# A change to a kernel

A Trainium2 kernel in Tile. Each change is traced through the code before it is run; then its result is given, and at the end why.

## The inputs

From the reference program:

~~~python
kernel_name = 'mk_cond_resid_d1_seqx_r2_855ae6'
def setup_inputs(seed: int=0):
    np.random.seed(seed)
    _w = jnp.asarray
    def _rec_inputs():
        import jax
        import jax.numpy as jnp
        _rk = jax.random.key(seed)
        x = -0.000125 + 0.9999 * jax.random.normal(jax.random.fold_in(_rk, 1), (8, 512, 1024), jnp.float32)
        _lenS = 512 - jax.random.randint(jax.random.fold_in(_rk, 7), (8,), 0, max(1, 512 // 4) + 1, jnp.int32)
        _lenS2 = 512 - jax.random.randint(jax.random.fold_in(_rk, 8), (8,), 0, max(1, 512 // 4) + 1, jnp.int32)
        cond_2048 = 7.82532e-05 + 0.0100527 * jax.random.normal(jax.random.fold_in(_rk, 11), (8, 1024), jnp.float32)
        return (x, cond_2048)
    x, cond_2048 = _rec_inputs()
    def _L0_cond_setup():
        import jax, jax.numpy as jnp
        import numpy as np
        NUM_BLOCKS = 8
        NUM_LAYERS = 4
        EPS = 1e-06
        key = jax.random.key(seed)
        ks = jax.random.split(key, 6)
        B, S, H = (4, 2048, 1024)
        inputs = jax.random.normal(ks[0], (B, S, H), dtype=jnp.float32)
        query_vectors = jax.random.normal(ks[1], (NUM_LAYERS, H), dtype=jnp.float32) * 0.01
        lim = float(np.sqrt(6.0 / (H + H)))
        Wk = jax.random.uniform(ks[2], (H, H), minval=-lim, maxval=lim, dtype=jnp.float32)
        Wo = jax.random.uniform(ks[3], (H, H), minval=-lim, maxval=lim, dtype=jnp.float32)
        rms_weight = jnp.ones((H,), dtype=jnp.float32)
        ln_gamma = jnp.ones((H,), dtype=jnp.float32)
        ln_beta = jnp.zeros((H,), dtype=jnp.float32)
        return {'inputs': inputs, 'layer_idx': 1, 'rms_weight': rms_weight, 'query_vectors': query_vectors, 'Wk': Wk, 'Wo': Wo, 'ln_gamma': ln_gamma, 'ln_beta': ln_beta}
    _L0_cond_all = _L0_cond_setup()
    _L0_cond_in = {k: v for k, v in _L0_cond_all.items() if k in ('rms_weight', 'Wk', 'Wo', 'ln_gamma', 'ln_beta')}
    del _L0_cond_all
    return {'x': x, 'cond_2048': cond_2048, 'L0_cond_rms_weight': _L0_cond_in['rms_weight'], 'L0_cond_Wk': _L0_cond_in['Wk'], 'L0_cond_Wo': _L0_cond_in['Wo'], 'L0_cond_ln_gamma': _L0_cond_in['ln_gamma'], 'L0_cond_ln_beta': _L0_cond_in['ln_beta']}
~~~

## The kernel

This version passes the check below.

~~~python
from contextlib import ExitStack
import concourse.bass as bass
import concourse.tile as tile
from concourse import mybir
from concourse._compat import with_exitstack
F32 = mybir.dt.float32
BF16 = mybir.dt.bfloat16
AF = mybir.ActivationFunctionType
ALU = mybir.AluOpType
AX = mybir.AxisListType
P = 128
EPS = 1e-6
BIG = 1e30
LAYER = 1
NBLK = 8
GROUPS = (2, 2, 4)
SLOTS = {"x": 13, "A": 2, "big": 3, "s": 2, "lt": 2, "pr": 1, "tab": 2, "blkT": 1,
         "bss": 1, "sm": 1, "sk": 1, "sum": 8, }
LOADS = "w00 w01 x00 x01 x02 x03 w02 w03 w10 w11 w12 w13"
WARM = 12
FORMS = "eyy"
STATS = "D" * 16
KINDS = "A" * 16 + "AAAD" * 4
UNITS = [[(2, "A")] * 2, [(2, "A")] * 2, [(2, "A")] * 4]
LAT = 0.15
EARLY = 0.3
ATT = (1000, 44, 60, 76)
PITCH = 2.45
class Buf:
    def __init__(self, fam, shape, dtype, name, turn=None):
        self.fam, self.shape, self.dtype, self.name, self.turn = fam, shape, dtype, name, turn
        self.users, self.slot, self.t = [], None, None
class Step:
    def __init__(self, name, eng, dur, fn, after, bufs, early, tail):
        self.name, self.eng, self.dur, self.fn = name, eng, dur, fn
        self.after, self.bufs, self.early, self.tail = list(after), list(bufs), early, tail
        self.next, self.due, self.start, self.end, self.fix, self.cap = [], 1e9, None, None, None, 1e9
class Plan:
    def __init__(self, slots):
        self.steps, self.slots = [], dict(slots)
    def add(self, name, eng, dur, fn, after=(), bufs=(), early=0.0, tail=0.0):
        s = Step(name, eng, dur, fn, [a for a in after if a is not None], bufs, early, tail)
        for a in s.after:
            a.next.append(s)
        for b in s.bufs:
            b.users.append(s)
        self.steps.append(s)
        return s
    def order(self):
        for s in reversed(self.steps):
            for n in s.next:
                s.due = min(s.due, n.due - n.dur - n.early - LAT - s.tail)
        rank = {s: min(s.due - s.dur, s.cap) if s.fix is None else s.fix for s in self.steps}
        waiting = {s: len(s.after) for s in self.steps}
        free = {e: 0.0 for e in ("PE", "ACT", "DVE", "POOL", "SP")}
        room = {f: list(range(n)) for f, n in self.slots.items()}
        left = {}
        ready = [s for s in self.steps if not waiting[s]]
        at = {s: 0.0 for s in ready}
        running, done, now = [], [], 0.0
        turns = {}
        for b in {b: None for s in self.steps for b in s.bufs}:
            if b.turn is not None:
                turns.setdefault(b.fam, []).append(b.turn)
        def fits(s):
            need = {}
            for b in s.bufs:
                if b.slot is None:
                    need[b.fam] = need.get(b.fam, 0) + 1
                    if b.turn is not None and b.turn > min(turns[b.fam]):
                        return False
            return all(len(room[f]) >= n for f, n in need.items())
        while len(done) < len(self.steps):
            for r in sorted([r for r in running if r.end + r.tail <= now + 1e-9], key=lambda r: r.end):
                running.remove(r)
                for b in r.bufs:
                    left[b] -= 1
                    if not left[b]:
                        room[b.fam].append(b.slot)
            moved = True
            while moved:
                moved = False
                for e in free:
                    if free[e] > now + 1e-9:
                        continue
                    can = [
                        s for s in ready
                        if s.eng == e and at[s] <= now + 1e-9
                        and fits(s)
                    ]
                    if not can:
                        continue
                    s = min(can, key=lambda s: rank[s])
                    for b in s.bufs:
                        if b.slot is None:
                            b.slot = room[b.fam].pop(0)
                            if b.turn is not None:
                                turns[b.fam].remove(b.turn)
                            left[b] = len(b.users)
                    ready.remove(s)
                    s.start, s.end = now, now + s.dur
                    free[e] = s.end
                    running.append(s)
                    done.append(s)
                    moved = True
                    for n in s.next:
                        waiting[n] -= 1
                        lag = 0.05 if n.eng == e and e != "SP" else LAT + s.tail
                        at[n] = max(at.get(n, 0.0), s.end + lag)
                        if not waiting[n]:
                            ready.append(n)
            later = [t for t in free.values() if t > now + 1e-9] + [at[s] for s in ready if at[s] > now + 1e-9]
            later += [r.end + r.tail for r in running if r.end + r.tail > now + 1e-9]
            if not later:
                assert len(done) == len(self.steps), [s.name for s in ready][:20]
                break
            now = min(later)
        return done
@with_exitstack
def block_attn_resid_kernel(
    ctx: ExitStack,
    tc: tile.TileContext,
    x: bass.AP,
    cond: bass.AP,
    rms_w: bass.AP,
    wk: bass.AP,
    wo: bass.AP,
    gamma: bass.AP,
    beta: bass.AP,
    out: bass.AP,
):
    nc = tc.nc
    B, S, H = x.shape
    HC = H // P
    QU = H // 4
    HF = QU // 2
    RT = 2
    VEC = 2
    assert sum(GROUPS) == B
    const = ctx.enter_context(tc.tile_pool(name="const", bufs=1))
    flow = ctx.enter_context(tc.tile_pool(name="flow", bufs=1))
    ps = ctx.enter_context(tc.tile_pool(name="ps", bufs=1, space=bass.MemoryType.PSUM))
    ctx.enter_context(tc.manual_schedule())
    plan = Plan(SLOTS)
    def flat(t):
        return t.rearrange("p a b -> p (a b)")
    def buf(fam, shape, name, dtype=F32, turn=None):
        return Buf(fam, shape, dtype, name, turn)
    def T(b):
        if b.t is None:
            pool = ps if b.fam in ("big", "s") else flow
            b.t = pool.tile(b.shape, b.dtype, tag=f"{b.fam}_{b.slot}", name=b.name)
        return b.t
    def fixed(shape, name, dtype=F32):
        return const.tile(shape, dtype, tag=name, name=name)
    xf = x.rearrange("b s h -> (b s) h")
    of = out.rearrange("b s h -> (b s) h")
    groups, at = [], 0
    for n, g in enumerate(GROUPS):
        lo, hi = at * S, (at + g) * S
        groups.append(dict(
            n=n, g=g, rows=4 * g, first=4 * at,
            x_v=xf[lo:hi].rearrange("(p t r) h -> t p r h", p=P, r=RT),
            out_v=of[lo:hi].rearrange("(p t r) h -> t p r h", p=P, r=RT),
        ))
        at += g
    sizes = sorted(set(GROUPS))
    GR, BR = 30, 31
    ident = fixed([P, P], "ident")
    diag4 = fixed([P, 32], "diag4")
    gbq = fixed([P, QU], "gbq")
    qw = fixed([P, QU], "qw")
    gam = fixed([P, H], "gam")
    junk = fixed([P, H], "junk", BF16)
    eps_t = fixed([P, 1], "eps_t")
    half_t = fixed([P, 4 * RT], "half_t")
    dots = [G for G in groups if FORMS[G["n"]] == "e"]
    gamq = {g == 4: fixed([P, QU], f"gamq{g}") for g in {G["g"] for G in dots}}
    own = {g: fixed([P, g], f"own{g}") for g in {G["g"] for G in dots}}
    for G in dots:
        G["xs"] = fixed([P, G["rows"], 4], f"xs{G['n']}")
        G["pst"] = fixed([P, 2], f"pst{G['n']}")
    bnt = fixed([P, 2, 6], "bnt")
    junkd = fixed([P, H], "junkd", BF16)
    pickgb = fixed([P, 2, P], "pickgb") if 4 in sizes else None
    b_v = Buf("A", [P, 4, QU], F32, "wq")
    b_w = Buf("A", [P, 6, P], F32, "wide")
    wq = lambda i: T(b_v)[:, i, :]
    blk = {g: fixed([P, 32], f"blk{g}") for g in sizes}
    direct = sorted({G["g"] for G in groups if not G["n"] or G in dots})
    spread = {g: fixed([P, 4, P], f"spread{g}") for g in direct}
    band = {g: fixed([P, P], f"band{g}") for g in sorted({G["g"] for G in groups[1:] if G not in dots})}
    pick = {g: fixed([P, 2, P], f"pick{g}") for g in sizes}
    far = {g: fixed([P, 32], f"far{g}") for g in sizes}
    stat = {
        k: [fixed([P, RT, 2, 32], f"stat{k[0]}{k[1]}_{i}") for i in range(2)]
        for k in sorted({(FORMS[G["n"]], G["g"]) for G in groups})
    }
    wkT = fixed([P, HC, H], "wkT")
    woT = fixed([P, HC, H], "woT")
    pool = nc.gpsimd
    def keep(v, pattern, base, mult, op=ALU.is_ge, fill=0.0):
        pool.affine_select(out=v, in_=v, pattern=pattern, compare_op=op, fill=fill, base=base, channel_multiplier=mult)
    def within(v, steps, base, width, fill=0.0):
        keep(v, steps, base, 1, fill=fill)
        keep(v, [[-s, n] for s, n in steps], width - 1 - base, -1, fill=fill)
    def spots(v, pattern, base, fill=1.0):
        keep(v, pattern, base, 1, ALU.not_equal, fill)
    def c_first():
        pool.memset(T(b_v), 0.0)
        pool.memset(gbq, 0.0)
        pool.memset(ident, 0.0)
        spots(ident, [[-1, P]], 0)
    def c_blk(g):
        pool.memset(blk[g], 1.0)
        within(blk[g], [[-16 // g, 32]], 0, 16 // g)
    def c_small():
        pool.memset(eps_t, EPS)
        pool.memset(half_t, -0.5)
        pool.memset(diag4, 0.0)
        for j in range(4):
            spots(diag4, [[-1, 32]], -32 * j)
        pool.memset(T(b_w), 0.0)
        for i, base in ((4, 0), (5, -GR)):
            spots(T(b_w)[:, i, :].rearrange("p (j m) -> p j m", j=4), [[-32, 4], [0, 32]], base)
        spots(T(b_w)[:, 0:4, :], [[-32, 4], [0, P]], -GR)
    def c_far(g):
        pool.memset(far[g], 0.0)
        for j in range(4):
            lo = far[g][32 * j : 32 * j + 32, : NBLK * g].rearrange("p (b n) -> p b n", n=NBLK)
            within(lo, [[-8, g], [0, NBLK]], 0, 8, fill=-BIG)
    def c_spread(g):
        pool.memset(spread[g], 1.0)
        within(spread[g].rearrange("p j (m i) -> p j m i", m=g), [[-32, 4], [-8, g], [0, P // g]], 0, 8)
    def c_band(g):
        pool.memset(band[g], 0.0)
        for h in range(2):
            lo = band[g][32 * h : 32 * h + 32].rearrange("p (m i) -> p m i", m=g)
            spots(lo, [[-1, g], [0, P // g]], -VEC)
    def c_pick(g):
        pool.memset(pick[g], 0.0)
        for k in range(2):
            v = pick[g][:, k, :].rearrange("p (r i m) -> p r i m", r=2, i=2)
            u = v[:, :, :, VEC : VEC + g]
            pool.memset(u, 1.0)
            within(u, [[0, 2], [-64, 2], [-8, g]], -32 * k, 8)
            if g == 4:
                pool.memset(pickgb[:, k, :], 0.0)
                v = pickgb[:, k, :].rearrange("p (r i m) -> p r i m", r=2, i=2)
            spots(v[:, :, :, 0:1], [[0, 2], [-64, 2], [0, 1]], -32 * k - GR, fill=-1.0 / H)
            spots(v[:, :, :, 1:2], [[0, 2], [-64, 2], [0, 1]], -32 * k - BR)
    def c_stat(form, g):
        if form == "e":
            pool.memset(own[g], 1.0)
            within(own[g], [[-(P // g), g]], 0, P // g)
        for t in stat[form, g]:
            pool.memset(t, 0.0)
            pool.memset(t[:, :, :, 1:2], 1.0)
            if form == "y":
                v = t[:, :, :, VEC : VEC + g]
                pool.memset(v, -1.0)
                within(v, [[0, RT], [0, 2], [-(P // g), g]], 0, P // g)
    first = plan.add("c_first", "POOL", 1.0, c_first, bufs=[b_v])
    c_b = {g: plan.add(f"c_blk{g}", "POOL", 0.5, lambda g=g: c_blk(g)) for g in sizes}
    small = plan.add("c_small", "POOL", 3.0, c_small, bufs=[b_w])
    c_f = {g: plan.add(f"c_far{g}", "POOL", 1.5, lambda g=g: c_far(g)) for g in sizes}
    c_p = {g: plan.add(f"c_pick{g}", "POOL", 1.5, lambda g=g: c_pick(g)) for g in sizes}
    c_sp = {g: plan.add(f"c_spread{g}", "POOL", 2.0, lambda g=g: c_spread(g)) for g in spread}
    c_bd = {g: plan.add(f"c_band{g}", "POOL", 0.6, lambda g=g: c_band(g)) for g in band}
    c_st = {k: plan.add(f"c_stat{k[0]}{k[1]}", "POOL", 1.2, lambda k=k: c_stat(*k)) for k in stat}
    def quarters(v):
        return v.rearrange("(j k) -> j k", j=4)
    def rows(t, k):
        return t.rearrange("(j m) c -> m j c", m=32)[k]
    def load_vectors():
        nc.scalar.dma_start(out=rows(wq(0), 0), in_=quarters(cond[LAYER]))
        nc.scalar.dma_start(out=rows(wq(1), 0), in_=quarters(rms_w))
        nc.scalar.dma_start(out=rows(gbq, GR), in_=quarters(gamma))
        nc.scalar.dma_start(out=rows(gbq, BR), in_=quarters(beta))
        nc.scalar.preload_act_table_set("natural_log_exp_and_others")
    vec = plan.add("vec", "ACT", 3.0, load_vectors, [first], [b_v], tail=2.0)
    rate = 2.45
    stage, xt = {}, {}
    loads = [(c[0], int(c[1]), int(c[2])) for c in LOADS.split()]
    loads += [("x", G["n"], t) for G in groups[1:] for t in range(G["rows"] // RT)]
    prev = None
    for kind, n, t in loads:
        b = buf("x", [P, RT, H], f"{kind}{n}_{t}")
        if kind == "w":
            src = (wk, wo)[n].rearrange("(q r f p) h -> f q p r h", q=2, r=2, f=2, p=P)[t // 2, t % 2]
        else:
            src = groups[n]["x_v"][t]
        prev = plan.add(
            f"ld_{kind}{n}_{t}", "SP", rate + (3.6 if prev is None else 0), lambda b=b, src=src: nc.sync.dma_start(out=T(b), in_=src),
            [], [b], tail=1.8,
        )
        prev.fix = len(xt) + len(stage) - 1000
        (stage if kind == "w" else xt)[n, t] = (b, prev)
    qb = plan.add("qrow", "DVE", 0.45, lambda: nc.vector.tensor_tensor(wq(2), wq(0), wq(1), ALU.mult), [vec], [b_v])
    b_q = buf("s", [P, QU], "pq")
    s = plan.add("pq", "PE", 0.7, lambda: nc.tensor.matmul(T(b_q), T(b_w)[:, 4, :], wq(2), start=True, stop=True), [qb, small], [b_q, b_v, b_w])
    qw_ok = plan.add("qw", "DVE", 0.4, lambda: nc.vector.tensor_copy(qw, T(b_q)), [s], [b_q])
    b_g = buf("big", [P, 4, QU], "pgam")
    def spread_gamma():
        for j in range(4):
            nc.tensor.matmul(T(b_g)[:, j, :], T(b_w)[:, j, :], gbq, start=True, stop=True)
    s = plan.add("pgam", "PE", 2.6, spread_gamma, [vec, small], [b_g, b_w])
    gam_ok = plan.add("gam", "ACT", 1.05, lambda: nc.scalar.copy(gam, flat(T(b_g))), [s], [b_g])
    b_h = buf("s", [P, QU], "pgq")
    s = plan.add("pgq", "PE", 0.7, lambda: nc.tensor.matmul(T(b_h), T(b_w)[:, 5, :], gbq, start=True, stop=True), [vec, small], [b_h, b_w])
    gamq_ok = {}
    for k in gamq:
        gamq_ok[k] = plan.add(f"gamq{k}", "ACT", 0.4, lambda k=k: nc.scalar.copy(gamq[k], T(b_h)), [s], [b_h])
    if False in gamq:
        def gamq_ends():
            for j in range(4):
                keep(gamq[False][32 * j : 32 * j + 32, :], [[0, QU]], GR - 1, -1, fill=1.0)
        gamq_ok[False] = plan.add("gamq1", "POOL", 1.6, gamq_ends, [gamq_ok[False]])
    b_u = buf("big", [P, 4, P], "unread")
    def warm():
        for i in range(WARM):
            nc.tensor.matmul(T(b_u)[:, i % 4, :], ident, ident, start=True, stop=True)
    if WARM:
        plan.add("warm", "PE", 4.6, warm, [first], [b_u])
    turned = {}
    def turn(which, s):
        sb, ld = stage[which, s]
        wT = (wkT, woT)[which].rearrange("p c (q f k) -> p c q f k", q=4, f=2)
        parts = []
        for h4 in range(2):
            pt = buf("big", [P, 4, RT * P], f"pt{which}_{s}_{h4}")
            def go(h4=h4, pt=pt):
                for c in range(4):
                    for r in range(RT):
                        nc.tensor.transpose(
                            T(pt)[:, c, r * P : (r + 1) * P], T(sb)[:, r, bass.ts(4 * h4 + c, P)], ident
                        )
            def evac(h4=h4, pt=pt):
                dst = wT[:, 4 * h4 : 4 * h4 + 4, 2 * (s % 2) : 2 * (s % 2) + 2, s // 2, :]
                src = T(pt).rearrange("p c (r k) -> p c r k", r=RT)
                (nc.scalar.copy if h4 == 0 else nc.vector.tensor_copy)(dst, src)
            a = plan.add(f"tr{which}_{s}_{h4}", "PE", 1.04, go, [ld, first], [sb, pt])
            parts.append(plan.add(
                f"ev{which}_{s}_{h4}", ("ACT", "DVE")[h4], (1.0, 1.2)[h4], evac, [a], [pt]
            ))
        turned[which, s] = parts
    for which in range(2):
        for s in range(4):
            turn(which, s)
    wk_ok = [p for s in range(4) for p in turned[0, s]]
    y_done = {}
    def attention(G):
        n, g, early = G["n"], G["g"], 2.0
        NB = NBLK * g
        def add(*a, **k):
            st = plan.add(*a, early=EARLY, **k)
            st.cap = ATT[n]
            return st
        bs = buf("s", [P, QU], f"bs{n}")
        nt = G["rows"] // RT
        last = groups[n - 1]["pc_ok"] if n else None
        for t in range(nt):
            xb, ld = xt[n, t]
            def sums(t=t, xb=xb):
                for r in range(RT):
                    for j in range(4):
                        nc.tensor.matmul(
                            T(bs)[32 * j : 32 * j + 32, :], blk[g], T(xb)[:, r, bass.ts(j, QU)],
                            start=(t == 0 and r == 0), stop=(t == nt - 1 and r == RT - 1),
                        )
            last = add(f"bs{n}_{t}", "PE", 1.05, sums, [ld, c_b[g], last], [bs, xb])
        bss = buf("bss", [P, QU], f"bss{n}")
        a = add(f"bss{n}", "ACT", 0.4, lambda: nc.scalar.copy(T(bss), T(bs)), [last], [bs, bss])
        pblk = buf("s", [P, 2, P], f"pblk{n}")
        def to_columns():
            for c in range(2):
                nc.tensor.transpose(T(pblk)[:, c, :], T(bss)[:, bass.ts(c, P)], ident)
        a = add(f"pblk{n}", "PE", 0.42, to_columns, [a, first], [pblk, bss])
        blkT = buf("blkT", [P, 2, 4, 32], f"blkT{n}")
        cols = add(
            f"blkT{n}", "DVE", 0.45,
            lambda: nc.vector.tensor_copy(T(blkT).rearrange("p c j m -> p (c j m)"), flat(T(pblk))), [a], [pblk, blkT],
        )
        def product(dst, wT, qs, lo, hi, cs=(0, HC)):
            for c in range(*cs):
                for j in qs:
                    nc.tensor.matmul(
                        dst[32 * j : 32 * j + 32, lo:hi], T(blkT)[:, c % 2, c // 2, :],
                        wT[:, c, j * QU + lo : j * QU + hi], start=(c == 0), stop=(c == HC - 1),
                    )
        keys = buf("s", [P, QU], f"keys{n}")
        parts = ((0, HF, (0, HC), (0, 1)), (HF, QU, (0, HC), (2, 3)))
        if n:
            parts = [(0, QU, (2 * i, 2 * i + 2), range(4)) for i in range(4)]
        k = None
        for i, (lo, hi, cs, need) in enumerate(parts):
            k = add(
                f"keys{n}_{i}", "PE", 3.88 / len(parts),
                lambda lo=lo, hi=hi, cs=cs: product(T(keys), wkT, range(4), lo, hi, cs),
                [cols, k, *(p for s in need for p in turned[0, s])], [keys, blkT],
            )
        sm = buf("sm", [P, 68], f"sm{n}")
        sk = buf("sk", [P, 2], f"sk{n}")
        ss = lambda: T(sm)[:, 0:1]
        rk = lambda: T(sm)[:, 1 : 1 + NB]
        lv = lambda: T(sm)[:, 33 : 33 + NB]
        wc = lambda: T(sk)[:, 1:2]
        a1 = add(
            f"kss{n}", "ACT", 0.6,
            lambda: nc.scalar.activation(junk[:, :QU], T(keys), AF.Square, accum_out=ss()), [k], [keys, sm],
        )
        a2 = add(
            f"kq{n}", "DVE", 0.55,
            lambda: nc.vector.scalar_tensor_tensor(
                junkd[:, :QU], T(keys), 1.0, qw, ALU.mult, ALU.mult, accum_out=T(sk)[:, 0:1]
            ), [k, qw_ok], [keys, sk],
        )
        pc = buf("s", [P, 4, 32], f"pc{n}")
        row = lambda i: T(pc)[:, i, :NB]
        one = lambda i: T(pc)[:, 3, i : i + 1]
        def over_partitions():
            nc.tensor.matmul(row(0), ss().to_broadcast([P, P]), diag4[:, :NB], start=True, stop=True)
            nc.tensor.matmul(row(1), T(sk)[:, 0:1].to_broadcast([P, P]), diag4[:, :NB], start=True, stop=False)
            nc.tensor.matmul(row(1), ident, far[g][:, :NB], start=False, stop=True)
        pc_ok = add(f"pc{n}", "PE", 0.82, over_partitions, [a1, a2, small, c_f[g]], [pc, sm, sk])
        G["pc_ok"] = pc_ok
        def rms():
            nc.scalar.activation(lv(), row(0), AF.Ln, bias=eps_t, scale=1.0 / H)
            nc.scalar.activation(rk(), lv(), AF.Exp, scale=-0.5)
        a = add(f"rk{n}", "ACT", 0.5, rms, [pc_ok], [pc, sm])
        def scores():
            nc.vector.scalar_tensor_tensor(row(2), row(1), -1.0, rk(), ALU.mult, ALU.mult)
            nc.vector.tensor_reduce(T(sk)[:, 0:1], row(2), AX.X, ALU.min)
        a = add(f"sc{n}", "DVE", 0.4, scores, [a], [pc, sm, sk])
        a = add(
            f"ex{n}", "ACT", 0.4,
            lambda: nc.scalar.activation(row(0), row(2), AF.Exp, bias=T(sk)[:, 0:1], scale=-1.0, accum_out=one(16)),
            [a], [pc, sk],
        )
        def weights():
            nc.vector.reciprocal(one(17), one(16))
            nc.vector.scalar_tensor_tensor(
                row(1), row(0), one(17), diag4[:, :NB], ALU.mult, ALU.mult, accum_out=wc()
            )
        w_ok = add(f"wt{n}", "DVE", 0.5, weights, [a], [pc, sk])
        V = buf("s", [P, QU], f"V{n}")
        pr = buf("pr", [P, QU], f"pr{n}")
        pb = buf("big", [P, 4, QU], f"pb{n}")
        ptab = buf("s", [P, 2, QU], f"ptab{n}")
        tab = buf("tab", [P, 2 * QU], f"tab{n}")
        G["pb"], G["tab"] = pb, tab
        def scaled(lo, hi):
            if g == 4:
                nc.vector.tensor_scalar(T(pr)[:, lo:hi], T(V)[:, lo:hi], wc(), None, ALU.mult)
            else:
                nc.vector.scalar_tensor_tensor(
                    T(pr)[:, lo:hi], T(V)[:, lo:hi], wc(), gbq[:, lo:hi], ALU.mult, ALU.add
                )
        def spread_out(lo, hi):
            for j in range(4):
                nc.tensor.matmul(T(pb)[:, j, lo:hi], spread[g][:, j, :], T(pr)[:, lo:hi], start=True, stop=True)
        def spread_tab():
            for h in range(2):
                r = slice(32 * h, 32 * h + 32)
                nc.tensor.matmul(flat(T(pb)[:, 2 * h : 2 * h + 2, :]), band[g][r, :], T(tab)[r, :], start=True, stop=True)
        v = None
        ends = []
        if n == 0:
            c = None
            for f in range(2):
                v = add(
                    f"V{n}_{f}", "PE", 1.94, lambda f=f: product(T(V), woT, range(4), f * HF, f * HF + HF),
                    [cols, c, pc_ok, *turned[1, 2 * f], *turned[1, 2 * f + 1]], [V, blkT],
                )
                c = add(f"pr{n}_{f}", "DVE", 0.35, lambda f=f: scaled(f * HF, f * HF + HF), [v, w_ok, vec], [V, pr, sk])
                ends.append(add(
                    f"pb{n}_{f}", "PE", 1.16, lambda f=f: spread_out(f * HF, f * HF + HF), [c, c_sp[g]], [pb, pr]
                ))
        else:
            wo_ok = [p for s in range(4) for p in turned[1, s]]
            for q in range(4):
                v = add(
                    f"V{n}_{q}", "PE", 0.97,
                    lambda q=q: product(T(V), woT, range(4), 0, QU, (2 * q, 2 * q + 2)), [cols, pc_ok, v, *wo_ok], [V, blkT],
                )
            c = add(f"pr{n}", "DVE", 0.45, lambda: scaled(0, QU), [v, w_ok, vec], [V, pr, sk])
            if G in dots:
                ends = [add(f"pb{n}", "PE", 1.85, lambda: spread_out(0, QU), [c, c_sp[g]], [pb, pr])]
        rows_of = pr
        if G in dots:
            rows_of = buf("bss", [P, QU], f"prg{n}")
            c = add(
                f"prg{n}", "POOL", 0.65, lambda: pool.tensor_tensor(T(rows_of), T(pr), gamq[g == 4], ALU.mult),
                [c, gamq_ok[g == 4]], [rows_of, pr],
            )
        def table():
            for k in range(2):
                nc.tensor.matmul(T(ptab)[:, k, :], pick[g][:, k, :], T(rows_of), start=True, stop=g < 4)
                if g == 4:
                    nc.tensor.matmul(T(ptab)[:, k, :], pickgb[:, k, :], gbq, start=False, stop=True)
        a = add(f"ptab{n}", "PE", 1.05 if g < 4 else 2.0, table, [c, c_p[g]], [ptab, rows_of])
        G["tab_ok"] = add(f"tab{n}", "ACT", 0.6, lambda: nc.scalar.copy(T(tab), flat(T(ptab))), [a], [ptab, tab])
        if n and G not in dots:
            ends = [add(f"pb{n}", "PE", 1.12, spread_tab, [G["tab_ok"], c_bd[g]], [pb, tab])]
        G["pb_ok"] = ends
        if G in dots:
            pst = G["pst"]
            def spread_stats():
                for h in range(2):
                    nc.vector.bn_stats(out=bnt[:, h, :], in_=flat(T(pb)[:, 2 * h : 2 * h + 2, :]))
                nc.vector.bn_aggr(out=pst, in_=bnt)
                nc.vector.tensor_scalar(pst[:, 1:2], pst[:, 1:2], EPS, None, ALU.add)
            G["pst_ok"] = add(f"pst{n}", "DVE", 1.7, spread_stats, ends, [pb])
    used = {k: 0 for k in stat}
    last_use = {}
    def unit(G, tiles, how):
        n, g = G["n"], G["g"]
        add = plan.add
        NU = RT * len(tiles)
        k0 = G["first"] + RT * tiles[0]
        sums = buf("sum", [P, 4, NU], f"sum{k0}")
        at = lambda i: (xt[n, tiles[i // RT]][0], i % RT)
        X = lambda i: T(at(i)[0])[:, at(i)[1], :]
        sq, ys = [], []
        if G in dots:
            dotted(G, tiles, how, sums, X)
            return
        for i in range(NU):
            xb, ld = xt[n, tiles[i // RT]]
            y = add(
                f"y{k0 + i}", "DVE", 1.15,
                lambda i=i: nc.vector.scalar_tensor_tensor(
                    X(i), X(i), 1.0, flat(T(G["pb"])), ALU.mult, ALU.add, accum_out=T(sums)[:, 0, i : i + 1]
                ), [ld, *G["pb_ok"]], [xb, sums, G["pb"]],
            )
            ys.append(y)
            sq.append(add(
                f"sq{k0 + i}", "ACT", 1.27,
                lambda i=i: nc.scalar.activation(
                    junk, X(i), AF.Square, bias=T(sums)[:, 0, i : i + 1], scale=-float(H),
                    accum_out=T(sums)[:, 1, i : i + 1],
                ), [y], [xb, sums],
            ))
        def std():
            v = T(sums)
            if how == "P":
                pool.tensor_scalar(v[:, 2, :], v[:, 1, :], 1.0 / H**3, EPS, ALU.mult, ALU.add)
                pool.tensor_tensor(v[:, 3, :], v[:, 2, :], half_t[:, :NU], ALU.pow)
            else:
                nc.scalar.activation(v[:, 2, :], v[:, 1, :], AF.Ln, bias=eps_t, scale=1.0 / H**3)
                nc.scalar.activation(v[:, 3, :], v[:, 2, :], AF.Exp, scale=-0.5)
        if how == "P":
            rs = add(f"std{k0}", "POOL", 1.3 if NU > 2 else 1.0, std, [*sq, small], [sums])
        else:
            rs = add(f"std{k0}", "ACT", 0.45, std, [*sq, small], [sums])
        for t in tiles:
            pair(G, t, sums, RT * (t - tiles[0]), ys, rs)
    def dotted(G, tiles, how, sums, X):
        add = plan.add
        n, xs, pst = G["n"], G["xs"], G["pst"]
        NU = RT * len(tiles)
        i0 = RT * tiles[0]
        k0 = G["first"] + i0
        mean, var = xs[:, i0 : i0 + NU, 0], xs[:, i0 : i0 + NU, 1]
        dot = []
        for t in range(len(tiles)):
            xb, ld = xt[n, tiles[t]]
            two = range(RT * t, RT * t + RT)
            if STATS[(k0 + RT * t) // RT] == "D":
                def moments(i):
                    for h in range(2):
                        nc.vector.bn_stats(out=bnt[:, h, :], in_=X(i)[:, bass.ts(h, 2 * QU)])
                    nc.vector.bn_aggr(out=xs[:, i0 + i, 0:2], in_=bnt)
                ok = [add(f"xs{k0 + i}", "DVE", 1.5, lambda i=i: moments(i), [ld], [xb]) for i in two]
            else:
                ok = []
                for i in two:
                    v = xs[:, i0 + i, :]
                    a = add(
                        f"xa{k0 + i}", "ACT", 1.27,
                        lambda i=i, v=v: nc.scalar.activation(junk, X(i), AF.Copy, accum_out=v[:, 2:3]), [ld], [xb],
                    )
                    ok.append(add(
                        f"xb{k0 + i}", "ACT", 1.27,
                        lambda i=i, v=v: nc.scalar.activation(
                            junk, X(i), AF.Square, bias=v[:, 2:3], scale=-float(H), accum_out=v[:, 3:4]
                        ), [a], [xb],
                    ))
                def moments(i):
                    nc.scalar.mul(xs[:, i0 + i : i0 + i + RT, 0], xs[:, i0 + i : i0 + i + RT, 2], 1.0 / H)
                    nc.scalar.mul(xs[:, i0 + i : i0 + i + RT, 1], xs[:, i0 + i : i0 + i + RT, 3], 1.0 / H**3)
                ok = [add(f"xs{k0 + RT * t}", "ACT", 0.45, lambda t=t: moments(RT * t), ok)]
            for i in two:
                dot.append(add(
                    f"y{k0 + i}", "DVE", 1.15,
                    lambda i=i: nc.vector.scalar_tensor_tensor(
                        junkd, X(i), xs[:, i0 + i, 0:1], flat(T(G["pb"])), ALU.subtract, ALU.mult,
                        accum_out=T(sums)[:, 0, i : i + 1],
                    ), [*ok, *G["pb_ok"]], [xb, sums, G["pb"]],
                ))
        def gather():
            v = T(sums)
            pool.tensor_scalar(v[:, 1, :], v[:, 0, :], 2.0 / H, pst[:, 1:2], ALU.mult, ALU.add)
            pool.tensor_tensor(v[:, 1, :], v[:, 1, :], var, ALU.add)
            pool.tensor_scalar(v[:, 0, :], mean, pst[:, 0:1], float(H), ALU.add, ALU.mult)
        def std():
            v = T(sums)
            if how == "P":
                pool.tensor_tensor(v[:, 3, :], v[:, 1, :], half_t[:, :NU], ALU.pow)
            else:
                nc.scalar.activation(v[:, 2, :], v[:, 1, :], AF.Ln)
                nc.scalar.activation(v[:, 3, :], v[:, 2, :], AF.Exp, scale=-0.5)
        a = add(f"va{k0}", "POOL", 0.65, gather, [*dot, G["pst_ok"], small], [sums])
        if how == "P":
            rs = add(f"std{k0}", "POOL", 1.0, std, [a], [sums])
        else:
            rs = add(f"std{k0}", "ACT", 0.45, std, [a], [sums])
        for t in tiles:
            pair(G, t, sums, RT * (t - tiles[0]), None, rs)
    def pair(G, t, sums, o, ys, rs):
        n, g = G["n"], G["g"]
        xb, ld = xt[n, t]
        k0 = G["first"] + RT * t
        add = plan.add
        X = lambda r: T(xb)[:, r, :]
        sg = (FORMS[n], g)
        i = used[sg] % 2
        used[sg] += 1
        st = stat[sg][i]
        seen = (lambda r: ld) if G in dots else (lambda r: ys[o + r])
        def means():
            v = T(sums)[:, :, o : o + RT]
            pool.tensor_tensor(
                st[:, :, :, 0], v[:, 0, :].unsqueeze(2).to_broadcast([P, RT, 2]),
                v[:, 3, :].unsqueeze(2).to_broadcast([P, RT, 2]), ALU.mult,
            )
            if G in dots:
                for h in range(2):
                    pool.tensor_tensor(
                        st[:, :, h, VEC : VEC + g], v[:, 3, :].unsqueeze(2).to_broadcast([P, RT, g]),
                        own[g].unsqueeze(1).to_broadcast([P, RT, g]), ALU.mult,
                    )
        a = add(f"mu{k0}", "POOL", 0.65 if G in dots else 0.22, means, [rs, c_st[sg], last_use.get((sg, i))], [sums])
        pl = buf("s", [P, P], f"pl{k0}")
        a = add(
            f"pl{k0}", "PE", 0.35,
            lambda: nc.tensor.transpose(T(pl), st.rearrange("p r i k -> p (r i k)"), ident), [a], [pl],
        )
        last_use[sg, i] = a
        lt = buf("lt", [P, P], f"lt{k0}")
        lt_ok = add(f"lt{k0}", "ACT", 0.27, lambda: nc.scalar.copy(T(lt), T(pl)), [a], [pl, lt])
        C = [buf("big", [P, 2, 2 * QU], f"C{k0 + r}", turn=k0) for r in range(RT)]
        A = [buf("A", [P, H], f"A{k0 + r}", turn=k0 + r) for r in range(RT)]
        at_A = lambda r: T(A[r])
        if G in dots and "G" in KINDS[k0 : k0 + RT]:
            A = [buf("x", [P, RT, H], f"A{k0}")] * RT
            at_A = lambda r: T(A[r])[:, r, :]
        scale = lambda r: T(sums)[:, 3, o + r : o + r + 1]
        kinds = KINDS[k0 : k0 + RT]
        m, need, fin = [None] * RT, [lt_ok, G["tab_ok"]], []
        for r, kind in enumerate(kinds):
            if kind in "AP":
                a = add(
                    f"A{k0 + r}", "ACT", 1.05,
                    lambda r=r: nc.scalar.activation(at_A(r), gam, AF.Identity, bias=1.0, scale=scale(r)),
                    [rs, gam_ok], [A[r], sums],
                )
                m[r] = add(
                    f"m{k0 + r}", "POOL", 2.37,
                    lambda r=r: pool.tensor_tensor(X(r), X(r), at_A(r), ALU.mult), [a], [A[r], xb],
                )
            elif kind == "D":
                a = add(
                    f"A{k0 + r}", "ACT", 1.05,
                    lambda r=r: nc.scalar.activation(flat(T(C[r])), gam, AF.Identity, bias=1.0, scale=scale(r)),
                    [rs, gam_ok], [C[r], sums],
                )
                m[r] = add(
                    f"m{k0 + r}", "DVE", 1.15,
                    lambda r=r: nc.vector.tensor_tensor(X(r), X(r), flat(T(C[r])), ALU.mult), [a], [C[r], xb],
                )
                need.append(m[r])
            elif kind == "G":
                m[r] = add(
                    f"m{k0 + r}", "POOL", 2.37,
                    lambda r=r: pool.tensor_tensor(at_A(r), X(r), gam, ALU.mult), [seen(r), gam_ok], [A[r], xb],
                )
        def whole(r, start, stop):
            for h in range(2):
                nc.tensor.matmul(T(C[r])[:, h, :], ident, X(r)[:, bass.ts(h, 2 * QU)], start=start, stop=stop)
        for r, kind in enumerate(kinds):
            if kind == "G":
                need.append(add(
                    f"I{k0 + r}", "PE", 1.9, lambda r=r: whole(r, True, False), [seen(r), *G["pb_ok"]], [C[r], xb]
                ))
        def outer():
            for r, kind in enumerate(kinds):
                for h in range(2):
                    lo = 32 * (2 * r + h)
                    nc.tensor.matmul(
                        T(C[r])[:, h, :], T(lt)[lo : lo + 32, :], T(G["tab"])[lo : lo + 32, :],
                        start=kind != "G", stop=kind != "P",
                    )
        c = add(f"C{k0}", "PE", 1.14, outer, need, [*C, lt, G["tab"]])
        for r, kind in enumerate(kinds):
            if kind == "G":
                fin.append(add(
                    f"f{k0 + r}", "DVE", 1.15,
                    lambda r=r: nc.vector.scalar_tensor_tensor(
                        X(r), at_A(r), scale(r), flat(T(C[r])), ALU.mult, ALU.add
                    ), [c, m[r]], [C[r], A[r], xb, sums],
                ))
            elif kind == "P":
                a = add(f"I{k0 + r}", "PE", 1.9, lambda r=r: whole(r, False, True), [m[r], c], [C[r], xb])
                fin.append(add(
                    f"f{k0 + r}", "ACT", 1.05, lambda r=r: nc.scalar.copy(X(r), flat(T(C[r]))), [a], [C[r], xb]
                ))
            else:
                fin.append(add(
                    f"f{k0 + r}", "DVE", 1.15,
                    lambda r=r: nc.vector.tensor_tensor(X(r), X(r), flat(T(C[r])), ALU.add), [c, m[r]], [C[r], xb],
                ))
        if k0 + RT == S * B // P:
            for r in range(RT):
                add(
                    f"st{k0 + r}", "SP", rate / 2, lambda r=r: nc.sync.dma_start(out=G["out_v"][t][:, r], in_=X(r)),
                    [fin[r]], [xb], tail=1.8,
                ).due = 60.0 + PITCH * (k0 + 1 + r)
            return
        add(
            f"st{k0}", "SP", rate, lambda: nc.sync.dma_start(out=G["out_v"][t], in_=T(xb)), fin, [xb], tail=1.8,
        ).due = 60.0 + PITCH * (k0 + 2)
    for G in groups:
        attention(G)
        at = 0
        for n, how in UNITS[G["n"]]:
            unit(G, list(range(at, at + n)), how)
            at += n
        assert at * RT == G["rows"]
    done = plan.order()
    for s in done:
        s.fn()
    block_attn_resid_kernel.plan = done
_INS = [
    "x", "cond_2048", "L0_cond_rms_weight", "L0_cond_Wk", "L0_cond_Wo", "L0_cond_ln_gamma", "L0_cond_ln_beta",
]
_OUTS = [((8, 512, 1024), "float32")]
def kernel(**inputs):
    import numpy as _np
    import concourse.bacc as _bacc
    import concourse.tile as _tile
    from concourse import mybir as _mybir
    from concourse.bass_utils import run_bass_kernel_spmd as _run
    nc = _bacc.Bacc("TRN2", target_bir_lowering=False, num_devices=1)
    arrays, args = {}, []
    for name in _INS:
        a = _np.ascontiguousarray(inputs[name])
        arrays[f"in_{name}_dram"] = a
        args.append(nc.dram_tensor(f"in_{name}_dram", a.shape, _mybir.dt.from_np(a.dtype), kind="ExternalInput").ap())
    for i, (shape, dtype) in enumerate(_OUTS):
        dt = _mybir.dt.from_np(_np.dtype(dtype))
        args.append(nc.dram_tensor(f"out_{i}_dram", shape, dt, kind="ExternalOutput").ap())
    with _tile.TileContext(nc) as tc:
        block_attn_resid_kernel(tc, *args)
    r = _run(nc, [arrays], core_ids=[0])
    got = tuple(r.results[0][f"out_{i}_dram"] for i in range(len(_OUTS)))
    return got[0]
~~~

## The check

Each version is built for the chip and then run in the instruction-level simulator with its race detector on. The run must end, and the outputs must be finite and agree with the reference within bounds. A version can fail by a data race, a semaphore race, a deadlock, NaN or inf, wrong values, a read of memory that it has not written, or a refusal by the build. The simulator fills memory that was never written with NaN and refuses most reads of bytes that still belong to an earlier tile. Tile gives a tile its slot at its first write; tiles of one tag take their slots in the order in which the code first writes them, while other ready work may be reordered; a deadlock over slots is found when the kernel is built.

## Change 1, to the kernel above

~~~diff
--- before.py
+++ after.py
@@ -18,10 +18,10 @@
          "bss": 1, "sm": 1, "sk": 1, "sum": 8, }
 LOADS = "w00 w01 x00 x01 x02 x03 w02 w03 w10 w11 w12 w13"
 WARM = 12
-FORMS = "eyy"
-STATS = "D" * 16
-KINDS = "A" * 16 + "AAAD" * 4
-UNITS = [[(2, "A")] * 2, [(2, "A")] * 2, [(2, "A")] * 4]
+FORMS = "eey"
+STATS = "DDDDDADADDDDDDDD"
+KINDS = "DDAAAAAAGGAAAAGG" + "AAAD" * 4
+UNITS = [[(2, "P")] * 2, [(2, "P")] * 2, [(2, "P")] * 4]
 LAT = 0.15
 EARLY = 0.3
 ATT = (1000, 44, 60, 76)
@@ -578,7 +578,7 @@
                     v = xs[:, i0 + i, :]
                     a = add(
                         f"xa{k0 + i}", "ACT", 1.27,
-                        lambda i=i, v=v: nc.scalar.activation(junk, X(i), AF.Copy, accum_out=v[:, 2:3]), [ld], [xb],
+                        lambda i=i, v=v: nc.scalar.activation(junk, X(i), AF.Identity, accum_out=v[:, 2:3]), [ld], [xb],
                     )
                     ok.append(add(
                         f"xb{k0 + i}", "ACT", 1.27,
~~~

### Trace

**1. The hunks.**
- `FORMS = "eey"`: group 1 (rows 8..15) moves to the dotted path. It gets `xs1` [P,8,4] and `pst1`, uses `gamq[False]`, `own[2]`, `spread[2]` and `stat["e",2]`, and `band` shrinks to g=4.
- `STATS`: indices 5 and 7 become A, which are group 1 tiles 1 and 3 (rows 10,11 and 14,15).
- `KINDS`: rows 0,1 become D, and rows 8,9 and 14,15 become G. G takes a buffer of family `x` and adds steps `I`, `m` and `f`.
- `UNITS`: every `std` goes to POOL with `ALU.pow`.
- `xa`: `AF.Copy` becomes `AF.Identity`.

**2. Constants of group 1.** Does each shared constant still exist? `direct` gives {2}, so `spread[2]` and `c_sp[2]` exist. `band` is {4}, used by group 2 alone. `pickgb` exists because 4 is in `sizes`. `rows_of` for group 1 takes a `bss` slot, as it does for group 0. All names are made.

**3. Kind G arithmetic.** For row 8, `m` writes `at_A(0) = X*gam`. `whole(r, True, False)` puts X in `C[0]`, and `outer` adds with `start=kind != "G"`, which is False. `f` gives `at_A*scale + C`, so x·gam·rstd + x + outer. Kind A gives x·(1+gam·rstd) + outer, which is the same value. Each half `T(C[r])[:, h, :]` is 512 fp32, one bank, and the first matmul there starts the group. The PSUM skill page says a later matmul without `first_mm` adds where the bit is set, so the sum holds. Closed by `start=kind != "G"`.

**4. Slots for G.** Can the extra `x` buffer stall the plan? `m8` waits for `ld_x1_0`, which follows all eight weight loads in `LOADS`. Group 0's four tiles need no extra `x` slot. At worst A8, A14 and eight x tiles of groups 0 and 1 hold ten of 13 slots. Group 1 does not wait for group 2, so its stores release slots. For `big`, `b.turn > min(turns[b.fam])` stops C8 before C0..C7 are placed, and pb1 + C8 + C9 fills the three. No cycle appears.

**5. POOL `std`.** For dotted groups, `v[:, 1, :]` is raised to `half_t` = -0.5. `small` is a dependence of `va`, which precedes `std`. In group 2, `v[:, 2, :]` is written just before it is used. NU=4 fits `half_t`'s 8 columns. These operands are in SBUF, which POOL may reach.

**6. Statistics by ACT.** For tile 1 of unit 0: k0=8, t=1, two=2,3. `xa10` writes `xs[:,2,2]`, `xb10` writes `xs[:,2,3]`; likewise row 3. Σ(sum−Hx)² = H³·var, and the multiply by 1/H³ returns var. Identity with no bias or scale sums x as Copy did. The formula itself is right.

**7. Which `moments` runs?** `dotted` defines `moments` in both branches of one `for t` loop. Tile 0 of unit 0 has `STATS[4]`='D' and queues `lambda i=i: moments(i)`; only `i` is bound early. Tile 1 has `STATS[5]`='A' and rebinds the same local name to the version with two `nc.scalar.mul` calls. Are the lambdas called before that rebinding? No: `plan.add` only stores `fn`, and `s.fn()` runs after `plan.order()`, long after `dotted` returned. So `xs8` and `xs9` call the ACT version.

**8. Follow it.** `xs8` calls `moments(0)`: it reads `xs[:, 0:2, 2]` and then `xs[:, 0:2, 3]`. Columns 2 and 3 are written only by `xa`/`xb`, which exist for local rows 2,3,6,7. Rows 0 and 1 are never written there; `xs1` is a `fixed` tile with no memset. `xs9` reads `xs[:, 1:3, 2]`, with row 1 again unwritten. No `bn_stats` for rows 8 and 9 is ever emitted. Unit 1 repeats this: `STATS[6]`='D', `STATS[7]`='A', so rows 4 and 5 are unwritten. Any emission order leaves those bytes unwritten.

**9. Other groups.** Group 0 has D for all four tiles, so each rebinding is an identical function. The unchanged all-D string therefore hid the late binding. Group 2 does not enter `dotted`.

**10. Weighing.** The certain fault is the read of unwritten `xs1` columns by `xs8`/`xs9`, on every schedule. If the read itself were let through, NaN from the fill would go on into `mean`, `var` and the output of rows 8 and 9, so a report as NaN is the near alternative. Nothing found in steps 2 to 6 comes ahead of it. The forecast is a failure by a read of memory never written.

Verdict before the run: it reads memory that it has not written, or goes out of bounds (chance of passing: 3 in 100).

### Result

The version read memory that it had not written, or went out of bounds.

~~~text
RuntimeError: Attempt to read data for sbuf tensor xs1_78 (id: 18) accessed memory that's uninitialized
~~~

## Trying a fix

Steps 7 and 8 found this fault: `xs1_78` is group 1's `xs1`, whose columns 2 and 3 are read by `xs8` and `xs9` through the rebound `moments`. Each queued lambda has to hold the function of its own branch, which default arguments supply without touching `STATS`.

~~~diff
--- before.py
+++ after.py
@@ -572,5 +572,5 @@
                         nc.vector.bn_stats(out=bnt[:, h, :], in_=X(i)[:, bass.ts(h, 2 * QU)])
                     nc.vector.bn_aggr(out=xs[:, i0 + i, 0:2], in_=bnt)
-                ok = [add(f"xs{k0 + i}", "DVE", 1.5, lambda i=i: moments(i), [ld], [xb]) for i in two]
+                ok = [add(f"xs{k0 + i}", "DVE", 1.5, lambda i=i, moments=moments: moments(i), [ld], [xb]) for i in two]
             else:
                 ok = []
@@ -590,5 +590,5 @@
                     nc.scalar.mul(xs[:, i0 + i : i0 + i + RT, 0], xs[:, i0 + i : i0 + i + RT, 2], 1.0 / H)
                     nc.scalar.mul(xs[:, i0 + i : i0 + i + RT, 1], xs[:, i0 + i : i0 + i + RT, 3], 1.0 / H**3)
-                ok = [add(f"xs{k0 + RT * t}", "ACT", 0.45, lambda t=t: moments(RT * t), ok)]
+                ok = [add(f"xs{k0 + RT * t}", "ACT", 0.45, lambda t=t, moments=moments: moments(RT * t), ok)]
             for i in two:
                 dot.append(add(
~~~

Rows 8, 9, 12 and 13 now get their `bn_stats` and `bn_aggr`, and rows 10, 11, 14 and 15 read only columns that `xa` and `xb` wrote. No step, dependence or buffer changes, so the plan and its space stay as in the version that was built. The remaining risk is a fault the early stop hid: kind G's accumulation across `whole` and `outer`, or `ALU.pow` on POOL. Both hold on reading, so a pass is likely. Chance of passing: 90 in 100.

The patched version passed the check.

The run confirms that binding `moments` when each lambda is made cures the fault, and that kind G, `AF.Identity` and POOL's `std` pass beside it; the patched version was not run on a chip. Nothing of the change is given up and no order is added. "Each queued lambda has to hold the function of its own branch" is too strong: the ACT lambdas already found theirs, since A is the last branch in both group 1 calls. The second edit is a guard that no run tested alone.

## Why change 1 failed

The deciding rule is Python's late binding: a lambda looks up a closed-over name when it is called, and a default argument fixes it when the lambda is made. It comes from the code's language, not from the chip.

In the passing kernel `STATS = "D" * 16` made every rebinding identical. A chip would be harmed (not run): by the code, rows 8, 9, 12 and 13 would get statistics from stale SBUF and no `bn_stats`.

The trace in hindsight. Step 7 decided it, and step 8 followed it through.

Step 4's worst case is too small: "At worst A8, A14 and eight x tiles of groups 0 and 1 hold ten of 13 slots." Family `x` also serves the eight weight loads and group 2's eight tiles, so all 13 slots can be taken. The patched version keeps the same steps, `KINDS` and `SLOTS`, and its pass settles that no deadlock follows.

Step 10 lists only rows 8 and 9 for the spread of bad values, though step 8 had already found unit 1, which adds rows 12 and 13. `half_t`'s 8 columns, the 1/H³ factor and `STATS` 5 and 7 recount correctly. No step rested on left-out lines.

To carry over. When a stored lambda runs after a name that it closes over may have been rebound, check which value it will see when it finally runs. A settings change that first mixes two branches defining a function of the same name is one way for this to surface.
